# A change to a kernel

A Trainium2 kernel in raw Bass. Each change is traced through the code before it is run; then its result is given, and at the end why.

## The inputs

From the reference program:

~~~python
kernel_name = 'mk_adaln_d1_jaxref_r4_70e246'
_drawn_inputs = setup_inputs
def setup_inputs(seed: int=0):
    np.random.seed(seed)
    _w = jnp.asarray
    def _L0_attn_setup():
        import jax, jax.numpy as jnp
        import numpy as np
        N_HEADS = 16
        D_MODEL = 256
        SEQ_LEN = 512
        BATCH = 4
        key = jax.random.key(seed)
        k1, k2, k3 = jax.random.split(key, 3)
        std = 1.0 / np.sqrt(D_MODEL)
        x = jax.random.normal(k1, (BATCH, SEQ_LEN, D_MODEL), dtype=jnp.float32)
        w_qkv = std * jax.random.normal(k2, (D_MODEL, 3 * D_MODEL), dtype=jnp.float32)
        w_o = std * jax.random.normal(k3, (D_MODEL, D_MODEL), dtype=jnp.float32)
        return {'x': x, 'w_qkv': w_qkv, 'w_o': w_o}
    _L0_attn_in = _L0_attn_setup()
    def _L0_ffn_setup():
        import jax, jax.numpy as jnp
        import numpy as np
        N_EXPERTS = 8
        TOP_K = 2
        D_MODEL = 256
        HIDDEN = 1024
        ROUTED_H = 256
        BATCH, SEQ = (2, 1024)
        key = jax.random.key(seed)
        ks = jax.random.split(key, 8)
        std = 0.02
        return {'x': jax.random.normal(ks[0], (BATCH, SEQ, D_MODEL), dtype=jnp.float32), 'w12': std * jax.random.normal(ks[1], (N_EXPERTS, 2 * ROUTED_H, D_MODEL), dtype=jnp.float32), 'w3': std * jax.random.normal(ks[2], (N_EXPERTS, D_MODEL, ROUTED_H), dtype=jnp.float32), 'shared_w1': std * jax.random.normal(ks[3], (HIDDEN, D_MODEL), dtype=jnp.float32), 'shared_w2': std * jax.random.normal(ks[4], (HIDDEN, D_MODEL), dtype=jnp.float32), 'shared_w3': std * jax.random.normal(ks[5], (D_MODEL, HIDDEN), dtype=jnp.float32), 'router_w': std * jax.random.normal(ks[6], (N_EXPERTS, D_MODEL), dtype=jnp.float32), 'expert_bias': jnp.zeros((N_EXPERTS,), dtype=jnp.float32)}
    _L0_ffn_in = _L0_ffn_setup()
    _L0_c = _w((lambda *s: np.random.randn(*s).astype(np.float32) * 0.05)(8, 256))
    _L0_wmod = _w((lambda *s: np.random.randn(*s).astype(np.float32) * 0.05)(256, 6 * 256) * 256 ** (-0.5))
    _d = {'L0_attn_x': _L0_attn_in['x'], 'L0_attn_w_qkv': _L0_attn_in['w_qkv'], 'L0_attn_w_o': _L0_attn_in['w_o'], 'L0_ffn_w12': _L0_ffn_in['w12'], 'L0_ffn_w3': _L0_ffn_in['w3'], 'L0_ffn_shared_w1': _L0_ffn_in['shared_w1'], 'L0_ffn_shared_w2': _L0_ffn_in['shared_w2'], 'L0_ffn_shared_w3': _L0_ffn_in['shared_w3'], 'L0_ffn_router_w': _L0_ffn_in['router_w'], 'L0_ffn_expert_bias': _L0_ffn_in['expert_bias'], 'L0_c': _L0_c, 'L0_wmod': _L0_wmod}
    _x0 = _d['L0_attn_x']
    _d['L0_attn_x'] = jax.random.normal(jax.random.fold_in(jax.random.key(seed), 1), (8, 1024, 256), dtype=_x0.dtype)
    del _x0
    return _d
def setup_inputs(seed=0):
    import zlib
    import numpy as np
    out = dict(_drawn_inputs(seed))
    spreads = {'L0_ffn_expert_bias': (0.0, 0.8)}
    factors = {'L0_ffn_w12': 8.0,
     'L0_ffn_w3': 8.0,
     'L0_ffn_shared_w1': 6.794,
     'L0_ffn_shared_w2': 6.728,
     'L0_ffn_shared_w3': 6.709,
     'L0_ffn_router_w': 8.0}
    for name, (base, spread) in spreads.items():
        noise = np.random.default_rng([zlib.crc32(name.encode()), seed]).standard_normal(out[name].shape)
        drawn = base * np.exp(spread * noise) if base else spread * noise
        out[name] = jnp.asarray(drawn.astype(out[name].dtype))
    for name, factor in factors.items():
        out[name] = (out[name] * factor).astype(out[name].dtype)
    return out
~~~

## The kernel

This version passes the check below. Parts that the changes do not touch are left out, as marked.

~~~python
from contextlib import ExitStack
import concourse.bass as bass
from concourse import mybir
ALU = mybir.AluOpType
ACT = mybir.ActivationFunctionType
AX = mybir.AxisListType
F32 = mybir.dt.float32
U32 = mybir.dt.uint32
I32 = mybir.dt.int32
BF16 = mybir.dt.bfloat16
F16 = mybir.dt.float16
P = 128
B, T, D = 8, 1024, 256
NH, HD = 16, 16
NT, NF = T // P, D // P
GH = 4
NG = NH // GH
VW = HD + 1
NE, RH, SH = 8, 256, 1024
# ... lines 20 to 29 left out
ROW_HALF = 64
PAIRS = GH // 2
# ... lines 32 to 56 left out
TOPK = 2
ROWS = 256
RT = ROWS // P
ROUND = (B - 1, 1)
LIST = tuple(n * T + ROWS for n in ROUND)
LISTS = (0, NE * LIST[0] + ROWS)
LIST_ROWS = LISTS[1] + NE * LIST[1] + ROWS
TILES = tuple((n * T * TOPK + NE * (ROWS - 1)) // ROWS for n in ROUND)
ALL_TILES = sum(TILES)
# ... lines 66 to 71 stand in the diff
UPS = 2 * NS * 2
DOWNS = NT
# ... lines 74 to 96 left out
for t, kind, *at in TAIL:
    if kind == "up":
        TAIL_AT.setdefault(t + 1, []).append(("hid", at[0]))
    elif kind == "place":
        for n in range(4):
# ... lines 102 to 109 stand in the diff
END_AT = [
    [("fetch", 4), ("fetch", 5), ("fetch", 6), ("fetch", 7)],
# ... lines 112 to 122 left out
END_STEPS = 56
# ... lines 124 to 134 left out
def tile_step(i):
    return [("xr", i + 2)] * (i + 2 < ALL_TILES) + [("tup", i + 1)] * (i + 1 < ALL_TILES) + [("ty", i)] + [("tlo", i + 1)] * (i + 1 < ALL_TILES)
# ... lines 137 to 156 left out
        for table in tables:
# ... lines 158 to 204 left out
BUFFERS = 3
BUSY = {"scores": 5, "values": 7, "max": 8, "up": 4, "down": 10, "op": 30, "ot": 17, "ln": 16, "router": 25, "turn": 17, "qk": 34, "v": 37,
        "turn_out": 4, "max_turn": 8, "rank": 4, "count": 1, "xr": 11, "tup": 32, "ty": 15}
READ = {"scores": 13, "max": 15, "up": 26, "down": 7, "op": 15, "ot": 12, "ln": 15, "router": 22, "turn": 14, "qk": 26, "v": 16,
        "max_turn": 14, "rank": 6, "count": 4, "xr": 18, "tup": 18, "ty": 9}
# ... lines 210 to 216 left out
    now, free, owner, took, after = 0, [0] * BUFFERS, list(was), {}, {}
    closed = set(was)
    for kind, *at in WORK[v]:
        for of, reader in READER.items():
# ... lines 221 to 224 left out
        if kind in RINGED and use not in took:
# ... lines 226 to 233 left out
        if kind in RINGED and kind not in READER and (kind not in PARTS_OF or at[1] == PARTS_OF[kind] - 1):
# ... lines 235 to 245 left out
DVE_LOOP = 102
DVE_LAST = 113
POOL_SET = 17 + 3 * NE + B
def adaln_layer(nc, x, w_qk, w_v, w_o, ffn_w, router_w, bias, c_t, w_mod, out):
    gates_dram = nc.dram_tensor("gates", [B, 4 * D], F32).ap()
    acc_dram = nc.dram_tensor("acc", [B * T + ROWS, D], F32).ap()
    list_dram = nc.dram_tensor("lists", [LIST_ROWS, RW // 2], F32).ap()
    ffn_parts = nc.dram_tensor("ffn_parts", [NE, P, 2 * UW], F16).ap()
    x_v = x.rearrange("b (t p) d -> b p t d", p=P)
    acc_v = acc_dram[0:B * T, :].rearrange("(b t p) d -> b p t d", b=B, p=P)
    spare_v = acc_dram[B * T:, :].rearrange("(t p) d -> p t d", p=P)
    with ExitStack() as ctx:
        def sb(name, shape, dt):
            return ctx.enter_context(nc.sbuf_tensor(name, shape, dt))
        def psum(name, shape, dt):
            return ctx.enter_context(nc.psum_tensor(name, shape, dt))
        def sem(name):
            return ctx.enter_context(nc.semaphore(name))
        arena = sb("arena", [P, 2 * NG * PAIRS * T + RING * 2 * GH * QC], F16)
# ... lines 265 to 298 left out
        desc = sb("desc", [P, NE], F32)
# ... lines 300 to 313 left out
        table = sb("table", [P, 2, ALL_TILES], I32)
        table_e = sb("table_e", [P, ALL_TILES], F32)
        tails = sb("tails", [P, NE], I32)
        tile_i = sb("tile_i", [P, TILES[0]], I32)
        ids = sb("ids", [P, B, NT], I32)
        pad_ids = sb("pad_ids", [P, RT], I32)
        hot_all = sb("hot_all", [P, B, 2 * B], F16)
        gb16 = sb("gb16", [2 * B, D], F16)
        eps = sb("eps", [P, 1], F32)
        qk_stack = arena[:, 0:2 * NG * PAIRS * T].rearrange("p (g m i n) -> p g m i n", g=NG, m=2, i=PAIRS)
        q_stack, k_stack = qk_stack[:, :, 0, :, :], qk_stack[:, :, 1, :, :]
        flat = arena[:, 2 * NG * PAIRS * T:].bitcast(F32)
# ... lines 326 to 328 left out
        row_ids = rows16[:, :, ID_AT:RW].bitcast(I32)
        rows32 = rows16[:, :, :].rearrange("p t n -> p (t n)").bitcast(F32).rearrange("p (t n) -> p t n", t=NT)
        pad_rows = rows32[:, 0:RT, :]
# ... lines 332 to 348 left out
        tile_scores = [x[:, :, SCORE_AT:ID_AT].bitcast(F32) for x in tile_in]
        tile_ids = [x[:, :, ID_AT:RW].bitcast(U32) for x in tile_in]
        table_tmp = [in_feat1, in_feat1[:, RT * RW:]]
        in_parts = parts[:, :, :, :].rearrange("p s a n -> p (s a n)")
        tile_feat = [in_parts[:, c * 4 * ROWS:(c + 1) * 4 * ROWS].rearrange("p (a f n) -> p a f n", a=2, f=NF) for c in range(2)]
        tile_hot = [in_parts[0:2 * B, (8 + c) * ROWS:(9 + c) * ROWS] for c in range(4)]
        late = flat[:, RING // 2 * GH * QC:]
        tile_silu = [late[:, c * 2 * ROWS:(c + 1) * 2 * ROWS] for c in range(2)]
        tile_out = [late[:, (2 + c) * 2 * ROWS:(3 + c) * 2 * ROWS].rearrange("p (t d) -> p t d", d=D) for c in range(2)]
        tile_hidden = [late[:, (4 + c) * 2 * ROWS:(5 + c) * 2 * ROWS].bitcast(F16).rearrange("p (a h n) -> p a h n", a=2, h=2) for c in range(2)]
        tile_scale = [late[:, (6 + c) * 2 * ROWS:(7 + c) * 2 * ROWS] for c in range(2)]
        small = in_feat1[:, RT * RW + 512:]
        tile_sel = [small[:, c * RT * NE:(c + 1) * RT * NE].rearrange("p (t e) -> p t e", e=NE) for c in range(2)]
        tile_gate = [small[:, 64 + c * RT:64 + (c + 1) * RT] for c in range(4)]
        tile_id = [small[:, 128 + c * RT:128 + (c + 1) * RT].bitcast(U32) for c in range(4)]
        bank = [psum(f"bank{i}", [P, 1024], F32) for i in range(BUFFERS)]
        pv = psum("pv", [P, 512], F32)
        misc = psum("misc", [P, 512], F32)
        attended = [pv, misc]
        bank_b = [x[:, :].bitcast(F16) for x in bank]
        weights_in, pool_set, gates_stored = sem("weights_in"), sem("pool_set"), sem("gates_stored")
# ... lines 370 to 376 left out
        gates_in, gb_row_in, part_done = sem("gates_in"), sem("gb_row_in"), sem("part_done")
# ... lines 378 to 391 left out
        router_full, score_ready, chosen_ready = sem("router_full"), sem("score_ready"), sem("chosen_ready")
        rank_full, slots_ready, carried, count_full = sem("rank_full"), sem("slots_ready"), sem("carried"), sem("count_full")
        listed_done = sem("listed_done")
        up_full, silu_ready, hidden_ready = sem("up_full"), sem("silu_ready"), sem("hidden_ready")
        hidden_high, hidden_low = sem("hidden_high"), sem("hidden_low")
        down_full, out_scaled, out_ready = sem("down_full"), sem("out_scaled"), sem("out_ready")
        gb_in = sem("gb_in")
        pads_made, pads_out, table_ready, experts_in = sem("pads_made"), sem("pads_out"), sem("table_ready"), sem("experts_in")
        rows_in = [sem(f"rows_in{c}") for c in range(2)]
        tile_turned, tile_taken = sem("tile_turned"), sem("tile_taken")
        gate_step, gate_ready, id_ready = sem("gate_step"), sem("gate_ready"), sem("id_ready")
# ... lines 403 to 409 stand in the diff
        def past(count):
            return not isinstance(count, int) or count > 0
# ... lines 412 to 422 left out
            return f * DOWNS + (k + 1)
        def at_half(f, h):
# ... lines 425 to 430 stand in the diff
        LISTED = 16 * TOPK * NT // 2
        def buffer_of(v, use):
            return bank[USES[v][use]]
        def buffer_b(v, use):
            return bank_b[USES[v][use]]
        TILE_BANK = {"xr": 0, "tup": 1, "ty": 2}
        @block.sync
        def _(sp):
            def load_x1(hb):
                sp.dma_start(rows[:, :, :], x_v[bass.ds(hb, 1)].rearrange("o p t d -> (o p) t d")).then_inc(x1_in, 16)
            def load_x(b, h):
                t = slice(4 * h, 4 * h + 4)
                sp.dma_start(x_sb[:, t, :], x_v[bass.ds(b, 1)].rearrange("o p t d -> (o p) t d")[:, t, :]).then_inc(x_in[h], 16)
# ... lines 444 to 449 left out
            def stack(hb, g):
                sp.wait_ge(part_low, at_group(hb, g))
                for i in range(len(Q_PART)):
                    for s in range(2):
                        to, of = slice(ROW_HALF * s + HD * i, ROW_HALF * s + HD * i + HD), HD * PAIRS * s
# ... lines 455 to 461 left out
            def list_rows(row, n=ROWS):
                return list_dram[bass.ds(row, n), :].rearrange("(t p) d -> p t d", p=P)
            def fetch(e):
                g = ((e + 1) * 2 * UW - 1) // (2 * PAIRS * T)
                sp.wait_ge(exp_done, at_unit(B - 1, min(g, NG - 1) * GROUP + GROUP - 1))
                sp.wait_ge(expert_stored[e % 2], 16 * (e // 2 + 1))
                if g >= NG:
# ... lines 469 to 478 stand in the diff
                f = b - 1
                units, tail, spill, head = BODY[v]
                for kind, *at in WORK[v]:
                    if kind == "qk":
# ... lines 483 to 499 left out
                    elif kind == "store":
                        h = at[0]
                        sp.wait_ge(out_ready, at_down(f, 4 * h + 3))
                        apart(sp)
                        t = slice(4 * (h % 2), 4 * (h % 2) + 4)
                        sp.dma_start(acc_v[bass.ds(f + h // 2, 1)].rearrange("o p t d -> (o p) t d")[:, t, :], norm[:, t, :]).then_inc(part_done, 16)
# ... lines 506 to 519 stand in the diff
                            row = sp.value_load(tails[0:1, e:e + 1], min_val=e * LIST[0], max_val=(e + 1) * LIST[0] - ROWS)
                            sp.dma_start(list_rows(row), pad_rows).then_inc(pads_out, 16)
                    elif kind == "first_tiles":
                        sp.wait_ge(pads_out, PADS_OUT)
                        sp.wait_ge(listed_done, at_half(B - 2, 1) * LISTED)
# ... lines 525 to 558 left out
            sp.dma_start(gb16[B:2 * B, :], gb_low).then_inc(gb_in, 16)
# ... lines 560 to 565 left out
            with sp.Fori(2, B - 1) as b:
                batch(b, "loop")
            batch(B - 1, "last")
            batch(B, "end")
# ... lines 570 to 585 stand in the diff
        def _(pool):
            gp = nc.gpsimd
            gp.memset(ident[:, :], 0.0).then_inc(pool_set, 1)
            gp.memset(mask[:, :], 0.0).then_inc(pool_set, 1)
            gp.memset(v_sb[:, :, :], 1.0).then_inc(pool_set, 1)
            for e in range(NE):
                gp.memset(desc[:, e:e + 1], float(NE - e)).then_inc(pool_set, 1)
            gp.memset(tri[:, :], 1.0).then_inc(pool_set, 1)
            gp.memset(ones[:, :], 1.0).then_inc(pool_set, 1)
            gp.memset(carry[:, :], 0.0).then_inc(pool_set, 1)
            for r in range(2):
                for e in range(NE):
                    gp.memset(list_at[:, r, e:e + 1], float(LISTS[r] + e * LIST[r])).then_inc(pool_set, 1)
            gp.iota(tile_i[:, :], [[1, TILES[0]]], 0, 0).then_inc(pool_set, 1)
            gp.iota(ids[:, :, :].rearrange("p b t -> p (b t)"), [[P, B * NT]], 0, 1).then_inc(pool_set, 1)
            gp.iota(pad_ids[:, :], [[P, RT]], B * T, 1).then_inc(pool_set, 1)
            gp.memset(hot_all[:, :, :], 0.0).then_inc(pool_set, 1)
            gp.memset(eps[:, :], EPS).then_inc(pool_set, 1)
            gp.memset(max_part[:, :, :, :], NEG).then_inc(pool_set, 1)
            pool.wait_ge(pool_set, 12 + 3 * NE)
            for b in range(B):
                gp.memset(hot_all[:, b, :].rearrange("p (r k) -> p r k", r=2)[:, :, b], 1.0).then_inc(pool_set, 1)
            gp.affine_select(tri[:, :], tri[:, :], [[1, P]], ALU.is_ge, 0.0, -1, -1).then_inc(pool_set, 1)
            gp.affine_select(ident[:, :], ident[:, :], [[-1, P]], ALU.not_equal, 1.0, 0, 1).then_inc(pool_set, 1)
            gp.affine_select(mask[:, :], mask[:, :], [[-1, P]], ALU.is_ge, NEG, 0, 1).then_inc(pool_set, 1)
            pool.wait_ge(pool_set, 15 + 3 * NE + B)
            gp.tensor_copy(ident_b[:, :], ident[:, :]).then_inc(pool_set, 1)
            gp.tensor_copy(ident_m[:, :], ident[:, :]).then_inc(pool_set, 1)
# ... lines 614 to 624 left out
            def row_rest(f, h):
# ... lines 626 to 629 left out
                gp.tensor_copy(rows16[:, t, HOT_AT:SCORE_AT], hot_all[:, bass.ds(f, 1), :].to_broadcast([P, 4, 2 * B])).then_inc(row_known, 1)
                gp.tensor_copy(row_ids[:, t, :], ids[:, bass.ds(f, 1), t].rearrange("p o t -> p t o")).then_inc(row_known, 1)
            def scatter(f, m):
                h = m // 4
                if m % 4 == 0:
                    pool.wait_ge(slots_ready, at_half(f, h))
                    apart(pool)
                    pool.wait_ge(row_known, f * 6 + (3 * h + 3))
                    apart(pool)
                    pool.wait_ge(row_low, at_half(f, h))
                    apart(pool)
                for n in range(2 * m, 2 * m + 2):
                    gp.indirect_dma_start(list_dram, bass.IndirectOffsetOnAxis(ap=slot_now[:, n % TOPK, n // TOPK:n // TOPK + 1], axis=0),
                                          rows32[:, n // TOPK, :], None).then_inc(listed_done, 16)
            def make_pads():
                pool.wait_ge(listed_done, at_half(B - 2, 0) * LISTED)
                gp.memset(pad_rows, 0.0).then_inc(pads_made, 1)
# ... lines 647 to 659 stand in the diff
            def add_rest(f, k):
                pool.wait_ge(out_scaled, at_down(f, k))
                gp.tensor_tensor(norm[:, k % NT, :], norm[:, k % NT, :], x_sb[:, k % NT, :], ALU.add).then_inc(out_ready, 1)
            def move_v(b):
# ... lines 664 to 668 left out
                gp.tensor_copy(to, v_last[:, :, :].rearrange("p t (h d) -> p t h d", d=HD)).then_inc(v_moved, 1)
            def batch(b, v):
                f = b - 1
                units, tail, spill, head = BODY[v]
                for kind, *at in WORK[v]:
# ... lines 674 to 678 left out
                    elif kind == "halves":
                        row_halves(f, at[0])
                    elif kind == "route":
                        row_rest(f, at[0])
                    elif kind == "pads":
                        make_pads()
                    elif kind == "ty":
                        add_tile(at[0])
                    elif kind == "scatter":
                        scatter(f, at[0])
                    elif kind == "hid":
# ... lines 690 to 703 left out
        def _(act):
            sc = nc.scalar
# ... lines 706 to 742 left out
            def exps(b, v, t):
# ... lines 744 to 748 left out
                of = buffer_of(v, ("scores", t))[:, :].rearrange("p (j n) -> p j n", j=GH)
# ... lines 750 to 757 left out
            def silu(f, v, k):
                act.wait_ge(hidden_low, at_up(f, k))
                act.wait_ge(up_full, at_up(f, k))
                of = buffer_of(v, ("up", k))[:, 0:512]
# ... lines 762 to 765 left out
            def hide(f, v, k):
# ... lines 767 to 774 left out
                sc.activation(hidden[:, 0, k % 8, :], silu_h[:, k % 2, :], ACT.Copy).then_inc(hidden_high, 1)
            def row_halves(f, v, h):
                if h == 0 or v in ("last", "end"):
                    act.wait_ge(head_turned, at_half(min(f + 1, B - 1), 1) if isinstance(f, int) else at_half(f + 1, 1))
                else:
                    act.wait_ge(head_turned, at_half(f + 2, 1))
                if v == "last" and h == 1 or v == "end":
                    act.wait_ge(listed_done, (at_half(f, h) - 2) * LISTED)
                if v == "end" and h == 0:
                    act.wait_ge(pads_out, 16 * ((RT + 1) * NE + 3))
# ... lines 785 to 814 stand in the diff
                units, tail, spill, head = BODY[v]
                for kind, *at in WORK[v]:
# ... lines 817 to 846 left out
                        tile_silu_of(at[0], buffer_of(v, ("tup", at[0])))
# ... lines 848 to 866 left out
            with act.Fori(2, B - 1) as b:
# ... lines 868 to 881 stand in the diff
            count = [0]
            def chain(ins, base):
                count[0] += 1
                ins.then_inc(dve_step, 1)
                dve.wait_ge(dve_step, base + count[0])
            def spread(base, x_of, t0, t1, done):
# ... lines 888 to 890 left out
                dve.wait_ge(dve_step, base + count[0])
# ... lines 892 to 1036 left out
            def make_table(r, v, base):
                n, first = TILES[r], r * TILES[0]
                length, tiles, end = (table_tmp[r][:, 8 * i:8 * i + 8] for i in range(3))
                index, which, start = (table_tmp[r][:, 24 + n * i:24 + n * (i + 1)] for i in range(3))
# ... lines 1041 to 1045 left out
                chain(vec.tensor_copy(length, buffer_of(v, ("count", r))[:, 0:NE]), base)
# ... lines 1047 to 1058 left out
                chain(vec.tensor_reduce(start, past, AX.X, ALU.add), base)
                chain(vec.tensor_tensor(index, index, start, ALU.subtract), base)
                chain(vec.tensor_scalar(index, index, float(ROWS), float(LISTS[r]), ALU.mult, ALU.add), base)
                chain(vec.scalar_tensor_tensor(index, which, float(LIST[r]), index, ALU.mult, ALU.add), base)
# ... lines 1063 to 1104 stand in the diff
                count[0] = 0
                base = {"first": DVE_SETUP, "second": DVE_SETUP + DVE_FIRST,
# ... lines 1107 to 1135 left out
                        mix_tile(at[0], buffer_of(v, ("tup", at[0])))
                    elif kind == "ty":
                        out_tile(at[0], buffer_of(v, ("ty", at[0])))
# ... lines 1139 to 1215 left out
            assert count[0] == DVE_SETUP, count[0]
            batch(0, "first")
            batch(1, "second")
            with dve.Fori(2, B - 1) as b:
# ... lines 1220 to 1237 stand in the diff
            s1 = [bank[2][:, 0:512], bank[2][:, 512:1024]]
            pe.wait_ge(c_ready, 1)
            pe.wait_ge(pool_set, POOL_SET)
# ... lines 1241 to 1379 left out
            def up(to, s, c, h, x, done):
                m, i = x // len(W_PART), x % len(W_PART)
                for f in range(NF):
                    last = mm(to[:, 512 * m:512 * m + 512], w_up[s][W_PART[i]][:, f, m * RH + h * P:m * RH + (h + 1) * P],
                              feat_parts[:, A_PART[i], f, c * 512:(c + 1) * 512],
# ... lines 1385 to 1406 stand in the diff
                    for m in range(2):
# ... lines 1408 to 1429 stand in the diff
            def down(f, to, k, i):
                t = k % 4
                for j in range(2 * NS):
                    last = mm(to[:, 0:D], hidden[:, A_PART[i], j, t * P:(t + 1) * P], w_down[j // 2][W_PART[i]][:, j % 2, :],
# ... lines 1434 to 1436 left out
            def batch(b, v):
                f = b - 1
                units, tail, spill, head = BODY[v]
                for kind, *at in WORK[v]:
# ... lines 1441 to 1512 left out
                    elif kind == "xr":
                        take(b, v, ("xr", at[0]))
                        tile_turn(at[0], buffer_b(v, ("xr", at[0])))
                    elif kind == "tup":
                        if at[0] == 0:
# ... lines 1518 to 1523 stand in the diff
                    elif kind == "turn":
                        turn1(b, v, at[0])
# ... lines 1526 to 1542 left out
            batch(1, "second")
            with pe.Fori(2, B - 1) as b:
# ... lines 1545 to 1565 stand in the diff
    from concourse.bass_utils import run_bass_kernel_spmd
    a = {n[3:]: np.asarray(v) for n, v in inputs.items()}
# ... lines 1568 to 1593 left out
~~~

## The check

Each version is built for the chip and then run in the instruction-level simulator with its race detector on. The run must end, and the outputs must be finite and agree with the reference within bounds. A version can fail by a data race, a semaphore race, a deadlock, NaN or inf, wrong values, a read of memory that it has not written, or a refusal by the build. The simulator fills memory that was never written with NaN and refuses most reads of bytes that still belong to an earlier tile. The race detector takes semaphore waits and drains, with what follows from them, as order. Queue order serves between TensorE's matmuls and transposes, except in the row-tile case below; on another engine it does not order a compute instruction's write after an earlier compute instruction's read, whatever the distance. It also counts as data races, when nothing orders them, two engines on one PSUM bank and 32-partition quadrant, reads included; two matmuls from different row tiles of one tiling mode into one bank and quadrant; and two Pool instructions in which different Q7 cores both read or both write the same 16 partitions, the cores being counted from each operand's start partition. A wait on an engine's compute instruction covers its earlier compute instructions. Most reads of SBUF or PSUM bytes last written under another tensor's name are refused, padding included.

## Change 1, to the kernel above

~~~diff
--- before.py
+++ after.py
@@ -66,6 +66,11 @@
 HOT_AT, SCORE_AT, ID_AT = 2 * D, 2 * D + 2 * B, 2 * D + 2 * B + 2 * NE
 RW = ID_AT + 2
 GB_SCALE = 4.0
+ALONE = 7
+MIXED = TILES[1] - ALONE
+ORDER = [(0, i) for i in range(TILES[0] - MIXED)]
+ORDER += [x for i in range(MIXED) for x in ((0, TILES[0] - MIXED + i), (1, i))]
+ORDER += [(1, i) for i in range(MIXED, TILES[1])]
 W_SCALE = 64.0
 W_PART, A_PART = (0, 1, 0), (0, 0, 1)
 UW = NF * 2 * RH + 2 * D
@@ -102,8 +107,10 @@
             TAIL_AT.setdefault(t + 1 + n, []).append(("scatter", 4 * at[0] + n))
 UNITS_OF_W = NS + NE
 FIRST_AT = {4 + 4 * n: [("share", n)] for n in range(UNITS_OF_W)}
-LAST_AT = {22: [("fetch", 0)], 32: [("pads",)], 34: [("fill",)], 42: [("fetch", 1)], 61: [("fetch", 2), ("fetch", 3)],
+LAST_AT = {22: [("fetch", 0)], 31: [("pads",)], 42: [("fetch", 1)], 61: [("fetch", 2), ("fetch", 3)],
            64: [("count", 0)], 66: [("table", 0)], 67: [("close",)], 76: [("first_tiles",)]}
+for n in range(NE + 1):
+    LAST_AT.setdefault(39 + 2 * n if n < 6 else 45 + 2 * n, []).append(("fill", n))
 END_FFN = [[("up", 0)]] + [[("hid", k - 1), ("up", k)] for k in range(1, 8)] + [[("hid", 7)]] + [[("down", k)] for k in range(4)]
 END_FFN += [[("up", 8), ("store", 0)]] + [[("hid", k - 1), ("up", k)] for k in range(9, 16)] + [[("hid", 15)]] + [[("down", k)] for k in range(4, 8)]
 END_FFN += [[("store", 1)]]
@@ -403,7 +410,8 @@
         tile_full, silu_done, tile_mixed = sem("tile_full"), sem("silu_done"), sem("tile_mixed")
         tile_high, tile_low = sem("tile_high"), sem("tile_low")
         scale_full, scale_ready = sem("scale_full"), sem("scale_ready")
-        y_full, y_ready, added, out_done = sem("y_full"), sem("y_ready"), sem("added"), sem("out_done")
+        y_full, y_ready, out_done = sem("y_full"), sem("y_ready"), sem("out_done")
+        added = [sem(f"added{r}") for r in range(2)]
         block = ctx.enter_context(nc.Block())
         def apart(engine):
             engine.sem_inc(waits_apart, 1)
@@ -425,6 +433,10 @@
             return f * 2 + (h + 1)
         def at_tile(i):
             return i + 1
+        def column(i):
+            return ORDER[i][1] + ORDER[i][0] * TILES[0]
+        def sums_of(engine, i):
+            engine.wait_ge(added[ORDER[i][0]], (ORDER[i][1] + 1) * ADDED)
         ADDED = 16 * RT
         STACK = 16 * 4 * len(Q_PART)
         SHIFTED = 16 * 2
@@ -469,10 +481,14 @@
                     sp.wait_ge(values_done, at_unit(B - 1, SLOTS - 1 - RING // 2))
                 sp.dma_start(experts[:, e, :], ffn_parts[e]).then_inc(experts_in, 16)
             def load_tile(i):
+                r, n = ORDER[i]
                 if i >= 2:
                     sp.wait_ge(tile_turned, at_tile(i - 2))
                     sp.wait_ge(id_ready, at_tile(i - 2))
-                row = sp.value_load(table[0:1, 0, i:i + 1], min_val=0, max_val=LIST_ROWS - ROWS)
+                if (r, n) == (1, 0):
+                    sp.wait_ge(listed_done, 2 * B * LISTED)
+                    sp.wait_ge(table_ready, 2)
+                row = sp.value_load(table[0:1, 0, column(i):column(i) + 1], min_val=0, max_val=LIST_ROWS - ROWS)
                 sp.dma_start(tile_rows[i % 2], list_rows(row)).then_inc(rows_in[i % 2], 16)
             PADS_OUT = 16 * ((RT + 1) * NE + 3)
             def batch(b, v):
@@ -506,14 +522,16 @@
                     elif kind == "fetch":
                         fetch(at[0])
                     elif kind == "fill":
+                        e = at[0]
                         sp.wait_ge(pads_made, 2)
-                        for e in range(NE):
+                        if e < NE:
                             to = list_dram[LISTS[1] + e * LIST[1]:LISTS[1] + (e + 1) * LIST[1], :].rearrange("(r t p) d -> p t r d", t=RT, p=P)
                             for t in range(RT):
                                 sp.dma_start(to[:, t], pad_rows[:, t:t + 1, :].to_broadcast([P, LIST[1] // ROWS, RW // 2])).then_inc(pads_out, 16)
-                        for row in (LISTS[1] - ROWS, LIST_ROWS - ROWS):
-                            sp.dma_start(list_rows(row), pad_rows).then_inc(pads_out, 16)
-                        sp.dma_start(spare_v, pad_rows[:, :, 0:D]).then_inc(pads_out, 16)
+                        else:
+                            for row in (LISTS[1] - ROWS, LIST_ROWS - ROWS):
+                                sp.dma_start(list_rows(row), pad_rows).then_inc(pads_out, 16)
+                            sp.dma_start(spare_v, pad_rows[:, :, 0:D]).then_inc(pads_out, 16)
                     elif kind == "close":
                         sp.wait_ge(table_ready, 1)
                         for e in range(NE):
@@ -570,16 +588,16 @@
             def copy_out(b0, b1):
                 sp.dma_start(out[b0:b1].rearrange("b (p t) d -> p b (t d)", p=P),
                              acc_dram[b0 * T:b1 * T, :].rearrange("(b p t) d -> p b (t d)", p=P, t=NT)).then_inc(out_done, 16)
+            last = ORDER.index((0, TILES[0] - 1))
             for i in range(END_STEPS + 4, ALL_TILES):
-                if i == TILES[0]:
-                    sp.wait_ge(listed_done, 2 * B * LISTED)
-                    sp.wait_ge(table_ready, 2)
                 load_tile(i)
-                if i == TILES[0] + 5:
-                    sp.wait_ge(added, ADDED * TILES[0])
-                    for b in range(B - 1):
-                        copy_out(b, b + 1)
-            sp.wait_ge(added, ADDED * ALL_TILES)
+                if i >= last + 3:
+                    if i == last + 3:
+                        sums_of(sp, last)
+                    copy_out(i - last - 3, i - last - 2)
+            for b in range(ALL_TILES - last - 3, B - 1):
+                copy_out(b, b + 1)
+            sums_of(sp, ALL_TILES - 1)
             copy_out(B - 1, B)
             sp.wait_ge(out_done, 16 * B)
         @block.gpsimd
@@ -647,13 +665,14 @@
                 pool.wait_ge(pads_made, 1)
                 gp.tensor_copy(row_ids[:, 0:RT, :], pad_ids[:, :].unsqueeze(2)).then_inc(pads_made, 1)
             def add_tile(i):
-                pool.wait_ge(part_done, 16 * (2 * B if i < TILES[0] else 2 * B + 2))
+                r, n = ORDER[i]
+                pool.wait_ge(part_done, 16 * (2 * B + 2 * r))
                 pool.wait_ge(y_ready, at_tile(i))
-                if i:
-                    pool.wait_ge(added, ADDED * i)
+                if n:
+                    pool.wait_ge(added[r], ADDED * n)
                 for t in range(RT):
                     gp.indirect_dma_start(acc_dram, bass.IndirectOffsetOnAxis(ap=tile_id[i % 4][:, t:t + 1], axis=0),
-                                          tile_out[i % 2][:, t, :], None, compute_op=ALU.add).then_inc(added, 16)
+                                          tile_out[i % 2][:, t, :], None, compute_op=ALU.add).then_inc(added[r], 16)
             def low(f, k):
                 pool.wait_ge(hidden_high, at_up(f, k))
                 gp.tensor_tensor(hidden[:, 1, k % 8, :], silu_h[:, k % 2, :], hidden[:, 0, k % 8, :], ALU.subtract).then_inc(hidden_low, 1)
@@ -785,30 +804,26 @@
                 act.wait_ge(norm2_ready, at_half(f, h))
                 t = slice(4 * h, 4 * h + 4)
                 sc.activation(rows16[:, t, 0:D], norm[:, t, :], ACT.Copy).then_inc(row_high, 1)
-            def take_rows(i, of, c=None):
-                c = i % 4 if c is None else c
+            def take_rows(i, of):
                 act.wait_ge(tile_turned, at_tile(i))
-                sc.activation(tile_feat[c % 2].rearrange("p a f n -> p (a f n)"), of[:, 0:4 * ROWS], ACT.Copy)
-                sc.activation(tile_hot[c], of[0:2 * B, 4 * ROWS:5 * ROWS], ACT.Copy).then_inc(tile_taken, 1)
-            def tile_silu_of(i, of, c=None):
-                c = i % 4 if c is None else c
-                if not isinstance(i, int) or i >= 2:
-                    act.wait_ge(tile_low, i - 1)
+                sc.activation(tile_feat[i % 2].rearrange("p a f n -> p (a f n)"), of[:, 0:4 * ROWS], ACT.Copy)
+                sc.activation(tile_hot[i % 4], of[0:2 * B, 4 * ROWS:5 * ROWS], ACT.Copy).then_inc(tile_taken, 1)
+            def tile_silu_of(i, of):
+                if i >= 2:
+                    act.wait_ge(tile_low, at_tile(i - 2))
                 act.wait_ge(tile_full, at_tile(i))
-                sc.activation(tile_silu[c % 2].rearrange("p (h n) -> p h n", h=2), of[:, :].rearrange("p (h m n) -> p h m n", h=2, m=2)[:, :, 0, :],
+                sc.activation(tile_silu[i % 2].rearrange("p (h n) -> p h n", h=2), of[:, :].rearrange("p (h m n) -> p h m n", h=2, m=2)[:, :, 0, :],
                               ACT.Silu, scale=1.0 / W_SCALE).then_inc(silu_done, 1)
-            def tile_hide(i, c=None):
-                c = i % 4 if c is None else c
-                if not isinstance(i, int) or i >= 2:
-                    act.wait_ge(y_full, i - 1)
+            def tile_hide(i):
+                if i >= 2:
+                    act.wait_ge(y_full, at_tile(i - 2))
+                    act.wait_ge(y_ready, at_tile(i - 2))
                 act.wait_ge(tile_mixed, at_tile(i))
-                sc.activation(tile_hidden[c % 2][:, 0, :, :].rearrange("p h n -> p (h n)"), tile_silu[c % 2], ACT.Copy).then_inc(tile_high, 1)
-                if not isinstance(i, int) or i >= 2:
-                    act.wait_ge(y_ready, i - 1)
+                sc.activation(tile_hidden[i % 2][:, 0, :, :].rearrange("p h n -> p (h n)"), tile_silu[i % 2], ACT.Copy).then_inc(tile_high, 1)
                 act.wait_ge(gate_ready, at_tile(i))
                 act.wait_ge(scale_full, at_tile(i))
                 for t in range(RT):
-                    last = sc.activation(tile_scale[c % 2][:, t * D:(t + 1) * D], pv[:, t * D:(t + 1) * D], ACT.Copy, scale=tile_gate[c][:, t:t + 1])
+                    last = sc.activation(tile_scale[i % 2][:, t * D:(t + 1) * D], pv[:, t * D:(t + 1) * D], ACT.Copy, scale=tile_gate[i % 4][:, t:t + 1])
                 last.then_inc(scale_ready, 1)
             def batch(b, v):
                 f = b - 1
@@ -868,14 +883,14 @@
                 batch(b, "loop")
             batch(B - 1, "last")
             batch(B, "end")
-            with act.Fori(END_STEPS // 4, (ALL_TILES - 2) // 4) as quad:
-                for c in range(4):
-                    i = quad * 4 + c
-                    take_rows(i + 2, bank_b[TILE_BANK["xr"]], (c + 2) % 4)
-                    tile_silu_of(i + 1, bank[TILE_BANK["tup"]], (c + 1) % 4)
-                    tile_hide(i + 1, (c + 1) % 4)
-            tile_silu_of(ALL_TILES - 1, bank[TILE_BANK["tup"]])
-            tile_hide(ALL_TILES - 1)
+            for i in range(END_STEPS, ALL_TILES):
+                for kind, n in tile_step(i):
+                    if kind == "xr":
+                        take_rows(n, bank_b[TILE_BANK["xr"]])
+                    elif kind == "tup":
+                        tile_silu_of(n, bank[TILE_BANK["tup"]])
+                    elif kind == "tlo":
+                        tile_hide(n)
         @block.vector
         def _(dve):
             vec = nc.vector
@@ -1063,42 +1078,30 @@
                 chain(vec.tensor_scalar(table[:, 0, first:first + n], index, float(LISTS[r] + NE * LIST[r]), None, ALU.min), base)
                 chain(vec.tensor_scalar(table_e[:, first:first + n], which, -1.0, float(NE), ALU.mult, ALU.add), base)
                 vec.tensor_scalar(table[:, 1, first:first + n], which, float(NE - 1), None, ALU.min).then_inc(table_ready, 1)
-            def know_tile(i, c=None):
-                c = i % 4 if c is None else c
-                if not isinstance(i, int):
-                    dve.wait_ge(rows_in[c % 2], (i - c % 2) * 8 + 16)
-                    apart(dve)
-                    e = table_e[:, bass.ds(i, 1)]
-                else:
-                    dve.wait_ge(rows_in[c % 2], (i // 2 + 1) * 16)
-                    e = table_e[:, i:i + 1]
-                vec.scalar_tensor_tensor(tile_sel[c % 2], desc[:, :].unsqueeze(1).to_broadcast([P, RT, NE]), e, tile_scores[c % 2],
-                                         ALU.is_equal, ALU.mult).then_inc(gate_step, 1)
+            def know_tile(i):
+                dve.wait_ge(rows_in[i % 2], (i // 2 + 1) * 16)
+                vec.scalar_tensor_tensor(tile_sel[i % 2], desc[:, :].unsqueeze(1).to_broadcast([P, RT, NE]), table_e[:, column(i):column(i) + 1],
+                                         tile_scores[i % 2], ALU.is_equal, ALU.mult).then_inc(gate_step, 1)
                 dve.wait_ge(gate_step, at_tile(i))
-                if not isinstance(i, int):
-                    apart(dve)
-                vec.tensor_reduce(tile_gate[c], tile_sel[c % 2], AX.X, ALU.add).then_inc(gate_ready, 1)
-                if not isinstance(i, int) or i >= 4:
-                    dve.wait_ge(added, (i - 3) * ADDED)
-                vec.tensor_copy(tile_id[c].unsqueeze(2), tile_ids[c % 2]).then_inc(id_ready, 1)
-            def mix_tile(i, of, c=None):
-                c = i % 4 if c is None else c
+                vec.tensor_reduce(tile_gate[i % 4], tile_sel[i % 2], AX.X, ALU.add).then_inc(gate_ready, 1)
+                if i >= 4:
+                    sums_of(dve, i - 4)
+                vec.tensor_copy(tile_id[i % 4].unsqueeze(2), tile_ids[i % 2]).then_inc(id_ready, 1)
+            def mix_tile(i, of):
                 dve.wait_ge(silu_done, at_tile(i))
                 h2 = of[:, :].rearrange("p (h m n) -> p h m n", h=2, m=2)[:, :, 1, :]
-                s = tile_silu[c % 2].rearrange("p (h n) -> p h n", h=2)
+                s = tile_silu[i % 2].rearrange("p (h n) -> p h n", h=2)
                 vec.scalar_tensor_tensor(s, h2, 1.0 / W_SCALE, s, ALU.mult, ALU.mult).then_inc(tile_mixed, 1)
-            def tile_rest(i, c=None):
-                c = i % 4 if c is None else c
+            def tile_rest(i):
                 dve.wait_ge(tile_high, at_tile(i))
-                hid = tile_hidden[c % 2].rearrange("p a h n -> p a (h n)")
-                vec.tensor_tensor(hid[:, 1, :], tile_silu[c % 2], hid[:, 0, :], ALU.subtract).then_inc(tile_low, 1)
-            def out_tile(i, of, c=None):
-                c = i % 4 if c is None else c
-                if not isinstance(i, int) or i >= 2:
-                    dve.wait_ge(added, (i - 1) * ADDED)
+                hid = tile_hidden[i % 2].rearrange("p a h n -> p a (h n)")
+                vec.tensor_tensor(hid[:, 1, :], tile_silu[i % 2], hid[:, 0, :], ALU.subtract).then_inc(tile_low, 1)
+            def out_tile(i, of):
+                if i >= 2:
+                    sums_of(dve, i - 2)
                 dve.wait_ge(scale_ready, at_tile(i))
                 dve.wait_ge(y_full, at_tile(i))
-                vec.tensor_tensor(tile_out[c % 2].rearrange("p t d -> p (t d)"), of[:, 0:RT * D], tile_scale[c % 2], ALU.mult).then_inc(y_ready, 1)
+                vec.tensor_tensor(tile_out[i % 2].rearrange("p t d -> p (t d)"), of[:, 0:RT * D], tile_scale[i % 2], ALU.mult).then_inc(y_ready, 1)
             def batch(b, v):
                 f = b - 1
                 units, tail, spill, head = BODY[v]
@@ -1220,18 +1223,16 @@
                 batch(b, "loop")
             batch(B - 1, "last")
             batch(B, "end")
-            with dve.Fori(END_STEPS // 4, (ALL_TILES - 2) // 4) as quad:
-                for c in range(4):
-                    i = quad * 4 + c
-                    know_tile(i + 2, (c + 2) % 4)
-                    mix_tile(i + 1, bank[TILE_BANK["tup"]], (c + 1) % 4)
-                    out_tile(i, bank[TILE_BANK["ty"]], c)
-                    tile_rest(i + 1, (c + 1) % 4)
-            i = ALL_TILES - 1
-            mix_tile(i, bank[TILE_BANK["tup"]])
-            out_tile(i - 1, bank[TILE_BANK["ty"]])
-            tile_rest(i)
-            out_tile(i, bank[TILE_BANK["ty"]])
+            for i in range(END_STEPS, ALL_TILES):
+                for kind, n in tile_step(i):
+                    if kind == "xr":
+                        know_tile(n)
+                    elif kind == "tup":
+                        mix_tile(n, bank[TILE_BANK["tup"]])
+                    elif kind == "ty":
+                        out_tile(n, bank[TILE_BANK["ty"]])
+                    elif kind == "tlo":
+                        tile_rest(n)
         @block.tensor
         def _(pe):
             mm = nc.tensor.matmul
@@ -1385,22 +1386,18 @@
                               start=(i == 0 and f == 0), stop=(i == len(W_PART) - 1 and f == NF - 1))
                 if x == PARTS_OF["up"] - 1:
                     last.then_inc(done, 1)
-            def tile_turn(i, to, c=None):
-                c = (i % 4 if c is None else c) % 2
-                pe.wait_ge(rows_in[c], (i // 2 + 1) * 16 if isinstance(i, int) else (i - c) * 8 + 16)
+            def tile_turn(i, to):
+                c = i % 2
+                pe.wait_ge(rows_in[c], (i // 2 + 1) * 16)
                 for t in range(RT):
                     for k in range(2 * NF):
                         nc.tensor.transpose(to[:, k * ROWS + t * P:k * ROWS + (t + 1) * P], tile_in[c][:, t, k * P:(k + 1) * P], ident_b[:, :])
                     last = nc.tensor.transpose(to[0:2 * B, 4 * ROWS + t * P:4 * ROWS + (t + 1) * P], tile_in[c][:, t, HOT_AT:SCORE_AT], ident_b[:, :])
                 last.then_inc(tile_turned, 1)
             def expert_of(i):
-                if not isinstance(i, int):
-                    apart(pe)
-                e = pe.value_load(table[0:1, 1, bass.ds(i, 1)], min_val=0, max_val=NE - 1)
+                e = pe.value_load(table[0:1, 1, column(i):column(i) + 1], min_val=0, max_val=NE - 1)
                 return lambda at, n: experts[:, bass.ds(e, 1), at:at + n].rearrange("p o n -> p (o n)")
-            def tile_up(i, to, c=None):
-                c4 = i % 4 if c is None else c
-                c = c4 % 2
+            def tile_up(i, to):
                 weights = expert_of(i)
                 pe.wait_ge(tile_taken, at_tile(i))
                 for h in range(2):
@@ -1408,22 +1405,21 @@
                         for x in range(len(W_PART)):
                             for f in range(NF):
                                 last = mm(to[:, 512 * h + ROWS * m:512 * h + ROWS * (m + 1)],
-                                          weights(W_PART[x] * UW + f * 2 * RH + m * RH + h * P, P), tile_feat[c][:, A_PART[x], f, :],
+                                          weights(W_PART[x] * UW + f * 2 * RH + m * RH + h * P, P), tile_feat[i % 2][:, A_PART[x], f, :],
                                           start=(x == 0 and f == 0), stop=(x == len(W_PART) - 1 and f == NF - 1))
                 last.then_inc(tile_full, 1)
-                if not isinstance(i, int) or i >= 1:
-                    pe.wait_ge(scale_ready, i)
+                if i >= 1:
+                    pe.wait_ge(scale_ready, at_tile(i - 1))
                 for t in range(RT):
-                    last = mm(pv[:, t * D:(t + 1) * D], tile_hot[c4][:, t * P:(t + 1) * P], gb16[:, :], start=True, stop=True)
+                    last = mm(pv[:, t * D:(t + 1) * D], tile_hot[i % 4][:, t * P:(t + 1) * P], gb16[:, :], start=True, stop=True)
                 last.then_inc(scale_full, 1)
-            def tile_down(i, to, c=None):
-                c = i % 4 if c is None else c
+            def tile_down(i, to):
                 weights = expert_of(i)
                 pe.wait_ge(tile_low, at_tile(i))
                 for t in range(RT):
                     for x in range(len(W_PART)):
                         for h in range(2):
-                            last = mm(to[:, t * D:(t + 1) * D], tile_hidden[c % 2][:, A_PART[x], h, t * P:(t + 1) * P],
+                            last = mm(to[:, t * D:(t + 1) * D], tile_hidden[i % 2][:, A_PART[x], h, t * P:(t + 1) * P],
                                       weights(W_PART[x] * UW + NF * 2 * RH + h * D, D),
                                       start=(x == 0 and h == 0), stop=(x == len(W_PART) - 1 and h == 1))
                 last.then_inc(y_full, 1)
@@ -1518,6 +1514,8 @@
                             pe.wait_ge(gb_in, 16)
                             pe.wait_ge(experts_in, 16 * NE)
                             pe.wait_ge(table_ready, 1)
+                        if ORDER[at[0]] == (1, 0):
+                            pe.wait_ge(table_ready, 2)
                         tile_up(at[0], take(b, v, ("tup", at[0])))
                     elif kind == "ty":
                         tile_down(at[0], take(b, v, ("ty", at[0])))
@@ -1545,21 +1543,19 @@
                 batch(b, "loop")
             batch(B - 1, "last")
             batch(B, "end")
-            with pe.Fori(END_STEPS // 4, (ALL_TILES - 2) // 4) as quad:
-                for c in range(4):
-                    i = quad * 4 + c
-                    pe.wait_ge(tile_taken, i + 2)
-                    tile_turn(i + 2, bank_b[TILE_BANK["xr"]], (c + 2) % 4)
-                    pe.wait_ge(tile_mixed, i + 1)
-                    tile_up(i + 1, bank[TILE_BANK["tup"]], (c + 1) % 4)
-                    pe.wait_ge(y_ready, i)
-                    tile_down(i, bank[TILE_BANK["ty"]], c)
-            for i in range(ALL_TILES - 2, ALL_TILES):
-                if i + 1 < ALL_TILES:
-                    pe.wait_ge(tile_mixed, i + 1)
-                    tile_up(i + 1, bank[TILE_BANK["tup"]])
-                pe.wait_ge(y_ready, i)
-                tile_down(i, bank[TILE_BANK["ty"]])
+            for i in range(END_STEPS, ALL_TILES):
+                for kind, n in tile_step(i):
+                    if kind == "xr":
+                        pe.wait_ge(tile_taken, at_tile(n - 1))
+                        tile_turn(n, bank_b[TILE_BANK["xr"]])
+                    elif kind == "tup":
+                        if ORDER[n] == (1, 0):
+                            pe.wait_ge(table_ready, 2)
+                        pe.wait_ge(tile_mixed, at_tile(n - 1))
+                        tile_up(n, bank[TILE_BANK["tup"]])
+                    elif kind == "ty":
+                        pe.wait_ge(y_ready, at_tile(n - 1))
+                        tile_down(n, bank[TILE_BANK["ty"]])
 def kernel(**inputs):
     import numpy as np
     import concourse.bacc as bacc
~~~

### Trace

1. Hunks in order.
   - New ORDER, interleaving round-0 and round-1 tiles.
   - LAST_AT: `pads` moves from 32 to 31, `fill` is split into nine.
   - `added` becomes two semaphores.
   - New helpers `column` and `sums_of`.
   - `load_tile` takes its table column from ORDER and gains the round-1 waits.
   - SP fill code is split, and the copy-out loop is rewritten.
   - Pool `add_tile` waits and increments per round.
   - ACT, DVE and PE: the quad loops become Python loops, and the register-index branches go.
   - PE gains `table_ready` waits.

2. Numbers. TILES = ((14336+2040)//256, (2048+2040)//256) = (63, 15), so ALL_TILES is 78. MIXED = 15−7 = 8. ORDER holds (0,0)..(0,54) at 0..54, then (0,55),(1,0),...,(0,62),(1,7) at 55..70, then (1,8)..(1,14) at 71..77. That is 78 entries. (1,0) is at 56 and `last` is 69. `column` gives n for round 0 and 63+n for round 1, which matches `first = r * TILES[0]` in `make_table`.

3. Does the fill still reach its counts? Pieces 0..5 fall at 39..49, and 6, 7, 8 at 57, 59, 61. Eight pieces give 16 DMAs and the last gives 3. `close` at 67 adds 8. The total is 27 = (RT+1)·NE+3, so PADS_OUT holds. `setdefault` appends to the existing entry at 61. The source `pad_rows` stays until the end batch, where ACT waits `pads_out` for all 27 before half 0. `pads` at 31 waits for half 0 of batch 6 to be listed. The scatter placement is in left-out lines.

4. Can the earlier round-1 load hang? Tile 56 is now loaded on SP inside the end batch, because the tail loop begins at 60. It waits `listed_done` for 2·B halves and `table_ready` 2. DVE's `know_tile(56)`, in step 54, waits for that load. So table 1 and the batch-7 scatter must stand earlier in the end schedule. The printed END_FFN has 27 entries against 56 steps, so there is room, but the END_AT lines that place the table are left out. No cycle is visible in what is printed. `table_tmp[1]` starts at RT·RW and takes 24+165 columns, below `small` at RT·RW+512, so it does not reach `small`.

5. Python loops in place of the quads.
   - PE at i=56: turn(58) waits `tile_taken` 58, up(57) waits `tile_mixed` 57, down(56) waits `y_ready` 56. The old loop waited i+2, i+1, i: the same values.
   - At i=76 there is no xr; up(77) and down(76) run. At i=77 only down(77) runs.
   - ACT and DVE follow the same `tile_step` order. The old tail ran mix 77, out 76, rest 77, out 77, and the new one does the same.

6. ACT's `tile_hide` now waits `y_ready` for i−2 before writing `tile_hidden`. At step 56 it hides 57 and needs tile 55's y, which the previous step makes. DVE's `out_tile(55)` does not depend on hide(57), so there is no cycle. `tile_silu_of` waits `tile_low` at i−1, as before.

7. Does PE read round-1 columns before DVE writes them? The `table_ready` 2 wait stands before tup 56, in the batch. SP waits for it in `load_tile(56)`. Later round-1 reads come after these waits on each queue.

8. Semaphore counts of `added`. `add_tile` waits `added[r] >= ADDED*n` before the DMAs of (r,n), so each semaphore has one tile's increments outstanding. `sums_of` waits (n+1)·32 on that tile's own semaphore. The two DMAs of a tile are both needed for the full count, so no other increment can meet a wait.

9. Buffers of the adds. `out_tile(i)` waits `sums_of(i-2)` before rewriting `tile_out[i % 2]`. `know_tile` waits for i−4 before rewriting `tile_id[i % 4]`. Both now wait on the right round's semaphore.

10. SP tail. At i=72, `sums_of(sp, 69)` waits `added[0]` for 63 tiles; loads up to 72 are already issued, and step 69 needs only xr 71. Copies 0..5 go at 72..77, copy 6 follows from range(6, 7), and copy 7 waits `added[1]` at 15·ADDED. Then 8 copies make 128. This neither hangs nor copies too early.

11. What did the old single `added` order? The old line `pool.wait_ge(added, ADDED * i)` held tile i's accumulates until tile i−1's had landed. Now (1,n) waits only for (1,n−1). `y_ready(i)` follows `sums_of(i-2)`, so it brings in tile i−2 and not tile i−1. Hence adjacent tiles of different rounds, such as 65 and 66, can both be in flight. The Trainium skill's DMA page says that accumulates on the same bytes are not held together even on one ring, and that the semaphore must be waited for.

12. Do the rounds share rows of `acc_dram`? Real rows do not: round 0 is batches 0..6, round 1 is batch 7. Padding does. `pad_ids` is `B * T + t*P + p`, and `pad_rows` with those ids fills both rounds' lists. All padding of either round therefore adds into the same 256 rows behind `spare_v`.

13. Do neighbours really name the same spare rows? Round 0's full-pad tile comes from row LISTS[1]−ROWS with ids 8192..8447. Round 0 has 14336 entries, that is 56 full tiles plus part tiles, typically near 60 used. Positions (0,61) and (0,62) are then usually full padding. (1,6) and (1,7) sit right after them. Round 1 has 2048 entries over 8 experts, so most experts end in a part tile whose row k, past c real rows, carries id 8192+k. Both such tiles add into 8192+c..8447 with no wait between them.

14. Is the value harmed? Padding has zero rows and zero scores, so the gate is 0 and the addition is zero. Spare rows are not copied out. The outputs stay right, and only the order is missing. Whether it is reported depends on the detector following the actual rows of an indirect DMA. The base already lets `copy_out` run beside round-1 adds into the same tensor, so whole-tensor treatment is excluded; row-exact treatment, or none, remains.

15. Forecast. Waits, counts and index mapping hold. The one gap is two unordered accumulates into the shared spare rows of `acc_dram`, from neighbouring tiles of different rounds. A row-exact detector should report a DRAM race. The unseen placement of table 1 is a smaller risk.

Verdict before the run: it fails with a data race (chance of passing: 42 in 100).

### Result

The version failed with a data race.

~~~text
RaceCondition: Single-core race (core 0)
READ(acc) without proper synchronization with prior op WRITE(acc) that updates added0 to 1888, but this READ only waited on added0 >= 1856. Both are SDMA packets (numbered per (queue, engine) ring, over the whole run, in the order their producers registered them): prior is packet #251 on SWDGE queue 0 (qPoolDynamic) engine 8; current is packet #253 on SWDGE queue 0 (qPoolDynamic) engine 8: same ring (engine 8), but no packet from #251 up to (not including) #253 carries DMB, and a bit on the later packet itself orders nothing before it. Remedy: DMB on the earlier packet (or one between them) if [cut]
Prior Instruction I-3590 :  PL DMACopy out=[dt.float32@acc_set:[[256, 8448], [1, 256]]] in=[dt.float32@arena_set+14080:[[16384, 128], [1, 256]], dt.uint32@feat1_set+1735:[[2048, 128], [1, 1]], R[Pool_last_index_3588]] queue=qPoolDynamic mode=Copy oob_is_err=True cce_op=AluOpType.add single_packet=False ant_dge_precooked=False  update:S[added0]+=16
Current Instruction I-3599 :  PL DMACopy out=[dt.float32@acc_set:[[256, 8448], [1, 256]]] in=[dt.float32@arena_set+13568:[[16384, 128], [1, 256]], dt.uint32@feat1_set+1737:[[2048, 128], [1, 1]], R[Pool_last_index_3597]] queue=qPoolDynamic mode=Copy oob_is_err=True cce_op=AluOpType.add single_packet=False ant_dge_precooked=False  update:S[added1]+=16
~~~

## Trying a fix

Steps 11 to 13 found it: `added0` 1888 is (0,58), position 61; the waited 1856 ends at (0,57). The current add is (1,3), position 62. The remedy text is cut. `add_tile` must wait for its neighbour, since one wait covers all spare rows.

~~~diff
--- before.py
+++ after.py
@@ -669,6 +669,6 @@
                 pool.wait_ge(part_done, 16 * (2 * B + 2 * r))
                 pool.wait_ge(y_ready, at_tile(i))
-                if n:
-                    pool.wait_ge(added[r], ADDED * n)
+                if i:
+                    sums_of(pool, i - 1)
                 for t in range(RT):
                     gp.indirect_dma_start(acc_dram, bass.IndirectOffsetOnAxis(ap=tile_id[i % 4][:, t:t + 1], axis=0),
~~~

Pool now issues each accumulate only after the preceding tile's full count, so packets of different rounds cannot meet, and by induction each semaphore's earlier increments are ordered too. ORDER, both semaphores and the early copies stay. Pool already issued the adds in this order, so no cycle arises. The remaining risk is a later fault that the early stop hid, such as one in the rewritten copy-out tail. Chance of passing: 87 in 100.

The patched version passed the check.

The passing run confirms that the wait removes the reported overlap; the patched version was not run on a chip. It cures the fault but orders more than needed: neighbouring tiles of different rounds now add one after the other even where they share no row, so that overlap is given up. "`add_tile` must wait for its neighbour" is too strong: separate spare rows per round should also serve, with more rows in `acc_dram` and `spare_v`, a second set of `pad_ids`, and padding written with its own round's ids.

## Why change 1 failed

The deciding rule is in the message, and the DMA page of the Trainium skill agrees: a ring does not hold a later accumulate's read until an earlier one's write has landed, so accumulates on the same bytes need a wait or an explicit drain between them. Before the change, `pool.wait_ge(added, ADDED * i)` supplied that wait for every tile, which made the shared padding ids safe.

On a chip a lost addition would be real, but these add zero (zeroed `pad_rows`, zero gate) to rows never copied out: by the code, only the checker objects.

The trace in hindsight. The forecast was right. Steps 11 to 13 decided it: the lost cross-round wait, then the shared padding rows. The reported pair is positions 61 and 62, earlier than the pairs the trace named.

Step 13 is false in its count, "56 full tiles plus part tiles". 14336/256 is exactly 56, so any part tile leaves at most 55 full.

Step 14's doubt about the detector is settled in part: it reports the missing order. That positions 55 and 56, equally unordered, were not what it named fits a detector that goes by row.

Steps 3 and 4 rested partly on left-out lines (scatter placement, round-1 table). The patched version keeps the tile order and the table's placement and passes, so step 4's smaller risk did not materialise.

To carry over. When one completion semaphore that serialised accumulating DMAs is split per stream, check every destination row the streams share, padding and dummy rows included, for an order that the old single wait supplied.
